# A change to a kernel

A Trainium2 kernel in raw Bass. Each change is traced through the code before it is run; then its result is given, and at the end why.

## The inputs

From the reference program:

~~~python
kernel_name = 'mk_flamingo_gated_d2_seqx_r8_606c4e'
~~~

The reference program's inputs, by name, type and shape:

~~~text
x: float32 [128, 64, 128]
ctx_1024: float32 [128, 64, 128]
mask_1x1xSxS2_ff0: float32 [1, 1, 64, 64]
mask_BxS2_bk1: bool [128, 64]
g_xattn: float32 [2]
g_ffn: float32 [2]
L0_xattn_Wq: float32 [128, 128]
L0_xattn_bq: float32 [128]
L0_xattn_Wk: float32 [128, 128]
L0_xattn_bk: float32 [128]
L0_xattn_Wv: float32 [128, 128]
L0_xattn_bv: float32 [128]
L0_xattn_Wo: float32 [128, 128]
L0_xattn_bo: float32 [128]
L0_ffn_router_w: float32 [8, 128]
L0_ffn_w_fc: float32 [8, 128, 512]
L0_ffn_b_fc: float32 [8, 512]
L0_ffn_w_proj: float32 [8, 512, 128]
L0_ffn_b_proj: float32 [8, 128]
L1_xattn_Wq: float32 [128, 128]
L1_xattn_bq: float32 [128]
L1_xattn_Wk: float32 [128, 128]
L1_xattn_bk: float32 [128]
L1_xattn_Wv: float32 [128, 128]
L1_xattn_bv: float32 [128]
L1_ffn_W1: float32 [512, 128]
L1_ffn_b1: float32 [512]
L1_ffn_W2: float32 [128, 512]
L1_ffn_b2: float32 [128]
~~~

## The kernel

This version passes the check below. Parts that the changes do not touch are left out, as marked.

~~~python
from contextlib import ExitStack
import concourse.bass as bass
from concourse import mybir
ALU = mybir.AluOpType
ACT = mybir.ActivationFunctionType
AX_X = mybir.AxisListType.X
F32 = mybir.dt.float32
F32R = mybir.dt.float32r
BF16 = mybir.dt.bfloat16
U8 = mybir.dt.uint8
U32 = mybir.dt.uint32
P = 128
BATCH, SEQ, DM = 128, 64, 128
NTOK = BATCH * SEQ
TILES = NTOK // P
QUAD = 4
SUPERS = TILES // QUAD
ST = QUAD * P
HEADS, DH = 16, 8
GROUPS = HEADS // 2
VW = 9
VB = 2 * GROUPS * VW
FMAX = 3.4028234663852886e38
LN_EPS = 1e-5
Q_SLOTS = (0, 0, 1, 1, 0, 2, 1, 2)
K_SLOTS = (0, 1, 0, 1, 2, 0, 2, 1)
# ... lines 27 to 42 stand in the diff
    ctx_t = sb("a_ctx_t", [P, 2, ST // SEQ, 2, SEQ], F32)
    qk = sb("a_qk", [P, 2, 2, ST], F32)
    parts = sb("a_parts", [P, 2, 2, 3, ST], BF16)
    stack = sb("a_stack", [P, 2, 2, GROUPS, ST], BF16)
    VALL = QUAD * 2 * VB
    vals = [sb(f"a_vals{u}", [P, VALL + SEQ], F32) for u in range(2)]
    probs = sb("a_probs", [P, 4, GROUPS, 2, SEQ], F32)
# ... lines 50 to 53 left out
    heads_t = sb("a_heads_t", [P, P], F32)
    parked = nc.dram_tensor("a_parked", (2, 2, 3, P, ST), BF16, kind="Internal").ap()
    ps_s = [ctx.enter_context(nc.psum_tensor(f"a_ps_s{j}", [P, GROUPS, SEQ], F32)) for j in range(2)]
    ps_pt = [ctx.enter_context(nc.psum_tensor(f"a_ps_pt{j}", [P, 4, P], F32)) for j in range(2)]
# ... lines 58 to 67 stand in the diff
    xt_sb, ct_sb = sem("a_xt_sb"), sem("a_ct_sb")
    q_ps, k_ps, qk_sb = sem("a_q_ps"), sem("a_k_ps"), sem("a_qk_sb")
    hi_cut, hi_off, mid_cut, split = (sem(f"a_{n}") for n in ("hi_cut", "hi_off", "mid_cut", "split"))
    parts_parked = sem("a_parts_parked")
    stacked = sem("a_stacked")
    v_ps, v_sb = sem("a_v_ps"), sem("a_v_sb")
    s_ps, s_sb = sem("a_s_ps"), sem("a_s_sb")
    top_ready, shifted, p_ready = sem("a_top_ready"), sem("a_shifted"), sem("a_p_ready")
    pt_ps, pt_sb = sem("a_pt_ps"), sem("a_pt_sb")
    o_ps, rsum_ready, o_sb = sem("a_o_ps"), sem("a_rsum_ready"), sem("a_o_sb")
# ... lines 78 to 86 stand in the diff
            step(i * 2 + 2, 0)
        for s in range(SUPERS - 3, SUPERS + 1):
            step(s, s % 2)
    def hold(eng):
        eng.sem_inc(held, 1)
    def known(n):
        return isinstance(n, int)
    def there(n, count):
        return not known(n) or 0 <= n < count
    def later(n, least):
        return not known(n) or n >= least
# ... lines 98 to 118 stand in the diff
                sp.dma_start(ctx_in[:, 1 - u], ctx_view[:, bass.ds(nxt * QUAD, QUAD), :]).then_inc(loaded, 16)
            nxt = s + 1
            if there(nxt, SUPERS):
                if later(nxt, 1):
                    sp.wait_ge(stacked, nxt * 512)
                    hold(sp)
                if later(nxt, 2):
                    sp.wait_ge(s_ps, (nxt - 1) * QUAD)
                    hold(sp)
                sp.wait_ge(parts_parked, nxt * 16 + 16)
                hold(sp)
                for x in range(2):
                    for slot, part in enumerate((Q_SLOTS, K_SLOTS)[x]):
# ... lines 132 to 135 left out
            nxt = s + 2
            if there(nxt, SUPERS):
                sp.wait_ge(split, nxt + 1)
                hold(sp)
                if later(nxt, 2):
                    sp.wait_ge(stacked, nxt * 512 - 512)
                    hold(sp)
                sp.dma_start(parked[u].rearrange("x r p t -> p x r t"), parts[:, u]).then_inc(parts_parked, 16)
        sweep(sp, step)
    @block.gpsimd
    def _(pool):
        for u in range(2):
            pool.memset(vals[u][:], 0.0).then_inc(consts, 1)
        pool.wait_ge(consts, 2)
        for u in range(2):
            for j in range(2):
# ... lines 152 to 158 stand in the diff
        def step(s, u):
            if there(s + 1, SUPERS):
                n = s + 1
                pool.wait_ge(xn_ready, n * QUAD + QUAD)
                xs = x_sb[:, bass.ds(n * QUAD, QUAD), :]
                pool.tensor_tensor(xs, xs, bo[:].unsqueeze(1).broadcast_to([P, QUAD, DM]), ALU.add)\
                    .then_inc(bo_added, 1)
            n = s + 2
            for j in range(QUAD):
                t = s * QUAD + j
                if j == 2 and there(n, SUPERS):
                    pool.wait_ge(hi_cut, n * 2 + 2)
                    pool.tensor_tensor(qk[:, u], qk[:, u], parts[:, u, :, 0, :], ALU.subtract).then_inc(hi_off, 1)
                if j == 3 and there(n, SUPERS):
                    pool.wait_ge(mid_cut, n + 1)
                    pool.tensor_tensor(parts[:, u, :, 2, :], qk[:, u], parts[:, u, :, 1, :],
                                       ALU.subtract).then_inc(split, 1)
                if there(t, TILES):
                    pool.wait_ge(top_ready, t + 1)
                    p = probs[:, j].rearrange("p g j k -> p (g j) k")
                    pool.tensor_tensor(p, p, top[:, j].unsqueeze(2).broadcast_to([P, HEADS, SEQ]),
                                       ALU.subtract).then_inc(shifted, 1)
# ... lines 181 to 187 stand in the diff
                t = s * QUAD + j
                if there(t - 2, TILES):
                    if later(t - 2, 2):
                        act.wait_ge(o_ps, t - 3)
# ... lines 192 to 195 left out
                if there(n, SUPERS) and j == 3:
                    act.wait_ge(hi_off, n + 1)
                    act.activation(parts[:, u, :, 1, :], qk[:, u], ACT.Copy).then_inc(mid_cut, 1)
                if there(t - 1, TILES):
                    act.wait_ge(shifted, t)
                    act.activation(probs[:, (j + 3) % 4], probs[:, (j + 3) % 4], ACT.Exp).then_inc(p_ready, 1)
                if there(t - 3, TILES):
                    act.wait_ge(ot_ps, t - 2)
                    act.activation(heads_t[:], ps_y[:, 0, :], ACT.Copy).then_inc(ot_sb, 1)
                if there(n, SUPERS) and j == 0:
# ... lines 206 to 210 left out
                    act.activation(ctx_t[:, u], ps_1[1][:].rearrange("p (b k) -> p b k", k=SEQ).unsqueeze(2)
                                   .broadcast_to([P, ST // SEQ, 2, SEQ]), ACT.Copy).then_inc(ct_sb, 1)
                if there(n, SUPERS) and j == 1:
                    if later(n, 2):
                        act.wait_ge(split, n - 1)
                        act.wait_ge(parts_parked, n * 16 - 16)
                    for x, ps, bias in ((0, q_ps, bq), (1, k_ps, bk)):
                        act.wait_ge(ps, n + 1)
# ... lines 219 to 228 stand in the diff
                t = s * QUAD + j
                if there(t - 2, TILES):
                    pe.wait_ge(p_ready, t - 1)
                    for h in range(2):
# ... lines 233 to 239 left out
                if there(t, TILES):
# ... lines 241 to 244 left out
                    hold(pe)
                    for gr in range(GROUPS):
                        for h in range(2):
                            for b in range(2):
                                at = slice(P * j + SEQ * b, P * j + SEQ * b + SEQ)
# ... lines 250 to 260 left out
                if there(n, SUPERS) and j == 0:
# ... lines 262 to 269 left out
                    pe.wait_ge(loaded, n * 16 + 16)
                    for k in range(QUAD):
                        mm = pe.transpose(ps_1[1][:, P * k:P * k + P], ctx_in[:, u, k, :], ident[:])
                    mm.then_inc(ct_ps, 1)
                if there(n, SUPERS) and j == 1:
                    pe.wait_ge(xt_sb, n + 1)
                    pe.matmul(ps_1[0][:], wq[:], xn_t[:], start=True, stop=True).then_inc(q_ps, 1)
# ... lines 277 to 282 stand in the diff
                        else:
                            pe.wait_ge(v_sb, nv * 4)
                        for b in range(4):
                            mm = pe.matmul(ps_1[h][:, P * b:P * b + P],
                                           ctx_t[:, 1 - u, 4 * h + b].rearrange("p a k -> p (a k)"), wv[:],
                                           start=True, stop=True)
                        mm.then_inc(v_ps, 1)
                if there(t - 2, TILES):
# ... lines 291 to 296 left out
                    for gr in range(GROUPS):
# ... lines 298 to 300 left out
                        rhs = vv[:, c:c + 2 * VB].rearrange("p (b w) -> p b w", b=2)[:, :, 0:SEQ] if \
                            c + 2 * VB <= VALL + SEQ else None
                        if rhs is None:
                            rhs = vv[:, c - 2 * VB + VB + SEQ:c + VB + SEQ].rearrange(
                                "p (b w) -> p b w", b=2)[:, :, VB - SEQ:VB]
                        mm = pe.matmul(ps_o[:, :, 2 * VW * gr:2 * VW * gr + SEQ], probs_t[:, j % 2, gr, :],
                                       rhs, start=True, stop=True)
                    mm.then_inc(o_ps, 1)
                if there(t - 3, TILES):
                    pe.wait_ge(ot_sb, t - 2)
                    pe.matmul(ps_y[:, 1, :], heads_t[:], wo[:], start=True, stop=True).then_inc(y_ps, 1)
# ... lines 312 to 319 stand in the diff
                if there(t - 3, TILES):
                    dve.wait_ge(o_ps, t - 2)
                    if later(t - 3, 1):
                        dve.wait_ge(ot_ps, t - 3)
                    for b in range(2):
                        o = ps_o[SEQ * b:SEQ * b + SEQ, b, 0:VB].rearrange("p (h w) -> p h w", w=VW)
                        dve.reciprocal(rsum[SEQ * b:SEQ * b + SEQ, :], o[:, :, DH]).then_inc(rsum_ready, 1)
                    for b in range(2):
                        rows = slice(SEQ * b, SEQ * b + SEQ)
                        o = ps_o[rows, b, 0:VB].rearrange("p (h w) -> p h w", w=VW)
                        dve.wait_ge(rsum_ready, t * 2 - 5 + b)
                        dve.tensor_tensor(heads[rows], o[:, :, 0:DH],
                                          rsum[rows, :].unsqueeze(2).broadcast_to([SEQ, HEADS, DH]),
                                          ALU.mult).then_inc(o_sb, 1)
                if there(t - 4, TILES):
# ... lines 335 to 338 left out
                    dve.scalar_tensor_tensor(out=xs, in0=ps_y[:, 1, :], scalar=tg[:, 0:1], in1=xs,
                                             op0=ALU.mult, op1=ALU.add).then_inc(x_out, 1)
                    if j % 2:
                        for k in range(2):
                            dve.wait_ge(x_out, t - 4 + k)
                            tile = t - 5 + k
                            xs = x_sb[:, bass.ds(tile, 1), :].rearrange("p a c -> p (a c)")
                            dve.bn_stats(stats[:, bass.ds(tile, 1), :].rearrange("p a c -> p (a c)"), xs)\
                                .then_inc(stats_out, 1)
                n = s + 3
                if there(n, SUPERS) and j == 1:
                    if later(n, 1):
                        dve.wait_ge(xt_ps, n)
                    for k in range(QUAD):
                        tile = n * QUAD + k
                        xs = x_sb[:, bass.ds(tile, 1), :].rearrange("p a c -> p (a c)")
                        dve.tensor_scalar(xn[:, k, :], xs, mean[:, bass.ds(tile, 1)], rstd[:, bass.ds(tile, 1)],
# ... lines 356 to 361 stand in the diff
                            dve.wait_ge(o_ps, (nv - 1) * QUAD)
                        for r in range(2):
                            rows = slice(64 * r, 64 * r + 64)
                            out = vals[1 - u][rows, 4 * VB * h:4 * VB * h + 4 * VB].rearrange(
                                "p (n g w) -> p n g w", n=4, g=GROUPS)[:, :, :, VW * r:VW * r + DH]
                            src = ps_1[h][rows, :].rearrange("p (n g w) -> p n g w", n=4, g=GROUPS)
                            bias = bv[rows, :].rearrange("p (g w) -> p g w", g=GROUPS)
                            dve.tensor_tensor(out, src[:, :, :, DH * r:DH * r + DH],
                                              bias[:, :, DH * r:DH * r + DH].unsqueeze(1)
                                              .broadcast_to([64, 4, GROUPS, DH]), ALU.add).then_inc(v_sb, 1)
                if there(t, TILES):
# ... lines 373 to 375 left out
                    for h in range(2):
                        dve.scalar_tensor_tensor(
                            out=probs[:, j, :, h, :], in0=ps_s[h][:], scalar=DH ** -0.5,
                            in1=mask[:].unsqueeze(1).broadcast_to([P, GROUPS, SEQ]),
                            op0=ALU.mult, op1=ALU.subtract).then_inc(s_sb, 1)
# ... lines 381 to 387 stand in the diff
    with eng.Fori(0, (SUPERS - peeled - 2) // 2) as i:
        step(i * 2 + peeled, 0)
        step(i * 2 + peeled + 1, 1)
    for s in range(SUPERS - 2, SUPERS + 2):
        step(s, s % 2)
def there(n, count):
    return not isinstance(n, int) or 0 <= n < count
def later(n, least):
    return not isinstance(n, int) or n >= least
def row(x, tile):
    return x[:, bass.ds(tile, 1), :].rearrange("p a c -> p (a c)")
def layer1_attention(nc, ctx, d, g, sb, sem):
    x_sb, ident, tg = g["x_sb"], g["ident"], g["tanh_gates"]
    stats, mean, rstd = g["stats"], g["mean"], g["rstd"]
    wq = sb("c_wq", [P, DM], F32)
    bq = sb("c_bq", [P, 1], F32)
# ... lines 404 to 415 left out
    gain = sb("c_gain", [P, 2, QUAD], F32)
    probs_t = sb("c_probs_t", [P, QUAD, P], F32)
    def bank(name):
        return ctx.enter_context(nc.psum_tensor(name, [P, QUAD, P], F32))
    ps_x, ps_q, ps_pt = (bank(f"c_ps_{n}") for n in ("x", "q", "pt"))
    ps_s, ps_o = ([bank(f"c_ps_{n}{u}") for u in range(2)] for n in "so")
    w_in, m_in, held, terms, mask_ready = (sem(f"c_{n}") for n in ("w_in", "m_in", "held", "terms", "mask_ready"))
# ... lines 423 to 425 left out
    pt_ps, pt_sb, o_ps, gain_step, x_out, stats_out = (
        sem(f"c_{n}") for n in ("pt_ps", "pt_sb", "o_ps", "gain_step", "x_out", "stats_out"))
    def hold(eng):
        eng.sem_inc(held, 1)
    block = ctx.enter_context(nc.Block())
    @block.sync
    def _(sp):
        sp.dma_start(wq[:], d["L1_xattn_Wq"]).then_inc(w_in, 16)
        sp.dma_start(bq[:], d["L1_xattn_bq"].rearrange("(p a) -> p a", a=1)).then_inc(w_in, 16)
# ... lines 435 to 456 left out
    def _(pool):
        def normalise(n):
# ... lines 459 to 461 left out
            pool.tensor_tensor(xn[:], x_sb[:, four, :], mean[:, four].unsqueeze(2).broadcast_to([P, QUAD, DM]),
                               ALU.subtract).then_inc(x_less, 1)
            pool.wait_ge(x_less, n + 1)
            pool.tensor_tensor(xn[:], xn[:], rstd[:, four].unsqueeze(2).broadcast_to([P, QUAD, DM]),
                               ALU.mult).then_inc(xn_ready, 1)
# ... lines 467 to 474 left out
        pool.memset(term_q[32:33, 0:SEQ], 1.0).then_inc(terms, 1)
        pool.memset(term_q[64:65, SEQ:P], 1.0).then_inc(terms, 1)
# ... lines 477 to 489 left out
    def _(act):
        act.wait_ge(w_in, 32)
        def step(s, u):
# ... lines 493 to 498 left out
            if there(n, SUPERS):
# ... lines 500 to 502 left out
                act.activation(q[:], ps_q[:].rearrange("p a b -> p (a b)"), ACT.Identity, bias=bq[:, 0:1]).then_inc(q_sb, 1)
# ... lines 504 to 516 left out
    def _(pe):
        pe.wait_ge(w_in, 32)
# ... lines 519 to 563 left out
        sweep(pe, step, peeled=4)
    @block.vector
    def _(dve):
        dve.wait_ge(w_in, 32)
        def step(s, u):
            if there(s - 1, SUPERS):
                dve.wait_ge(p_ready, s * 4)
                dve.reciprocal(gain[:, 1 - u], rsum[:, 1 - u]).then_inc(gain_step, 1)
                dve.wait_ge(gain_step, s * 2 - 1)
                dve.tensor_scalar(gain[:, 1 - u], gain[:, 1 - u], tg[:, 2:3], None, ALU.mult).then_inc(gain_step, 1)
            if there(s, SUPERS):
                dve.wait_ge(s_ps, s + 1)
                if later(s, 2):
                    dve.wait_ge(p_ready, s * 4 - 4)
                dve.tensor_reduce(ntop[:, u], ps_s[u][:], AX_X, ALU.max).then_inc(top_step, 1)
                dve.wait_ge(top_step, s + 1)
                dve.tensor_scalar(ntop[:, u], ntop[:, u], -1.0, None, ALU.mult).then_inc(top_ready, 1)
            p = s - 2
            if there(p, SUPERS):
                dve.wait_ge(gain_step, p * 2 + 2)
                dve.wait_ge(o_ps, p + 1)
                for k in range(QUAD):
                    xs = row(x_sb, p * QUAD + k)
                    dve.scalar_tensor_tensor(out=xs, in0=ps_o[u][:, k], scalar=gain[:, u, k:k + 1], in1=xs,
                                             op0=ALU.mult, op1=ALU.add).then_inc(x_out, 1)
                for k in range(QUAD):
                    dve.wait_ge(x_out, p * 4 + 1 + k)
                    tile = p * QUAD + k
                    dve.bn_stats(row(stats, tile), row(x_sb, tile)).then_inc(stats_out, 1)
                four = bass.ds(p * QUAD, QUAD)
                for e, op in enumerate((ALU.max, ALU.min)):
                    dve.tensor_reduce(g["ext"][:, e, four], x_sb[:, four, :], AX_X, op).then_inc(stats_out, 1)
# ... lines 596 to 598 left out
HID = 512
CHUNKS = HID // P
def layer1_ffn(nc, ctx, d, g, sb, sem):
    x_sb, ident, tg = g["x_sb"], g["ident"], g["tanh_gates"]
    mean, rstd = g["mean"], g["rstd"]
# ... lines 604 to 606 left out
    wq = [sb(f"d_wq{n}", [P, CHUNKS, P], BF16) for n in range(2)]
# ... lines 608 to 625 left out
    def qscale(dve, q, amax, namin, step, at):
        def then(ins, wait=True):
            nonlocal at
            at += 1
            ins.then_inc(step, 1)
            if wait:
                dve.wait_ge(step, at)
# ... lines 633 to 642 left out
    def bank(name, dt=F32):
        return ctx.enter_context(nc.psum_tensor(name, [P, CHUNKS, P], dt))
# ... lines 645 to 653 left out
    def hold(eng):
        eng.sem_inc(held, 1)
# ... lines 656 to 661 left out
    def _(sp):
        sp.dma_start(w1[:], d["L1_ffn_W1"].rearrange("(a p) c -> p a c", p=P)).then_inc(w_in, 16)
        sp.dma_start(w2[:], d["L1_ffn_W2"].rearrange("c (a p) -> c a p", p=P)).then_inc(w_in, 16)
        sp.dma_start(b1[:], d["L1_ffn_b1"].rearrange("(a p) -> p a", p=P), allow_slow_non_contiguous=True).then_inc(w_in, 16)
        sp.dma_start(b2[:], d["L1_ffn_b2"].partition_broadcast(P)).then_inc(w_in, 16)
# ... lines 667 to 673 left out
    def _(pool):
        pool.tensor_copy(ident16[:], ident[:]).then_inc(id16, 1)
        pool.wait_ge(w_in, 64)
        pool.tensor_scalar(b2[:], b2[:], tg[:, 3:4], None, ALU.mult).then_inc(id16, 1)
        pool.wait_ge(peak_ready, 4)
        pool.partition_all_reduce(peaks[:], peak[:], P, bass.bass_isa.ReduceOp.max).then_inc(peaks_ready, 1)
        def step(s, u):
            n = s + 2
            if there(n, SUPERS):
# ... lines 683 to 685 left out
                pool.tensor_tensor(xq32[:, u], x_sb[:, four, :], mean[:, four].unsqueeze(2).broadcast_to([P, QUAD, DM]),
                                   ALU.subtract).then_inc(x_less, 1)
                pool.wait_ge(x_less, n + 1)
                pool.tensor_tensor(xq32[:, u], xq32[:, u], rstd[:, four].unsqueeze(2).broadcast_to([P, QUAD, DM]),
                                   ALU.mult).then_inc(n_ready, 1)
# ... lines 691 to 695 left out
        with pool.Fori(0, SUPERS) as s:
            xs = x_sb[:, bass.ds(s * QUAD, QUAD), :]
            pool.tensor_tensor(xs, xs, b2[:].unsqueeze(1).broadcast_to([P, QUAD, DM]), ALU.add).then_inc(b2_added, 1)
    @block.scalar
    def _(act):
# ... lines 701 to 728 left out
    def _(pe):
# ... lines 730 to 770 left out
    def _(dve):
        for e in range(2):
            dve.tensor_tensor(ext[:, e], ext[:, e], mean[:], ALU.subtract).then_inc(ext_ready, 1)
        dve.wait_ge(ext_ready, 2)
        for e in range(2):
            dve.tensor_tensor(ext[:, e], ext[:, e], rstd[:], ALU.mult).then_inc(ext_ready, 1)
        dve.wait_ge(ext_ready, 4)
        dve.tensor_scalar(ext[:, 1], ext[:, 1], -1.0, None, ALU.mult).then_inc(ext_ready, 1)
# ... lines 779 to 781 left out
        dve.wait_ge(w_in, 64)
# ... lines 783 to 786 left out
        at = qscale(dve, qs[0], peaks[:, 0:1], peaks[:, 1:2], qstep, 0)
        dve.tensor_scalar(wscale[:], peaks[:, 2:4], 1.0 / 127.0, 1e-8, ALU.mult, ALU.max).then_inc(qstep, 1)
        dve.wait_ge(qstep, at + 1)
        dve.reciprocal(winv[:], wscale[:]).then_inc(qstep, 1)
# ... lines 791 to 822 left out
        at = qscale(dve, qs[1], hps[:, 0:1], hps[:, 1:2], qstep, at)
# ... lines 824 to 852 left out
EXPERTS = 8
RT = ST
REGION = NTOK + RT
# ... lines 856 to 859 left out
def mixture(nc, ctx, d, g, sb, sem):
    tokens_to = nc.dram_tensor("m_rows", (EXPERTS * REGION + SPARE * RT, RW), F32, kind="Internal").ap()
    results = nc.dram_tensor("m_results", (2 * NTOK + PADDED * RT, DM), F32, kind="Internal").ap()
# ... lines 863 to 874 left out
def route(nc, ctx, d, g, sem, tokens_to, wall, ball, tables, ends):
    x_sb, ident, tg, mean, rstd = g["x_sb"], g["ident"], g["tanh_gates"], g["mean"], g["rstd"]
    def sb(name, shape, dt):
        return ctx.enter_context(nc.sbuf_tensor(name, shape, dt))
    CT = 2 * QUAD
    NCH = TILES // CT
# ... lines 881 to 887 left out
    TE = [P, CT, EXPERTS]
    logits, work, first, second = (sb(f"r_{n}", TE, F32) for n in ("logits", "work", "first", "second"))
# ... lines 890 to 893 left out
    gate = sb("r_gate", [P, 2, CT], F32)
    place = sb("r_place", [P, 2, CT], F32)
    place_u = sb("r_place_u", [P, 2, TILES], U32)
    before = sb("r_before", [P, P], BF16)
# ... lines 898 to 902 left out
    end = sb("r_end", [P, EXPERTS], F32)
# ... lines 904 to 913 left out
    wk, wv = (sb(f"r_w{n}", [P, DM], F32) for n in "kv")
    bk = sb("r_bk", [P, 1], F32)
    bv = sb("r_bv", [P, DM], F32)
    ctx_in = sb("r_ctx_in", [P, 2, QUAD, DM], F32)
# ... lines 918 to 920 left out
    def bank(name, shape, dt=F32):
        return ctx.enter_context(nc.psum_tensor(name, shape, dt))
# ... lines 923 to 937 left out
    def hold(eng):
        eng.sem_inc(held, 1)
    def padding(eng, n, first):
        for columns, src in ((slice(0, DM), zeros[:].unsqueeze(1).broadcast_to([P, RT // P, DM])),
                             (slice(DM, RW), pad[:, n])):
            eng.dma_start(tokens_to[bass.ds(first, RT), columns].rearrange("(p r) w -> p r w", p=P), src)\
                .then_inc(padded, 16)
    def padding_of(eng, e):
        end = eng.value_load(ends[0:1, e:e + 1], min_val=e * REGION, max_val=e * REGION + NTOK)
# ... lines 947 to 955 left out
    with nc.Block() as block:
        @block.sync
        def _(sp):
# ... lines 959 to 980 left out
            ctx_view = d["ctx_1024"].rearrange("(a b) s c -> (b s) a c", b=2)
# ... lines 982 to 1002 left out
        def _(pool):
            pool.memset(before[:], 1.0).then_inc(consts, 1)
            pool.memset(ones[:], 1.0).then_inc(consts, 1)
            pool.memset(pad[:], 0.0).then_inc(consts, 1)
            pool.memset(zeros[:], 0.0).then_inc(consts, 1)
            pool.wait_ge(consts, 4)
            pool.affine_select(out=before[:], in_=before[:], compare_op=ALU.is_gt, fill=0.0, base=0,
                               pattern=[[1, P]], channel_multiplier=-1).then_inc(consts, 1)
            pool.iota(pad[:, :, :, 0], pattern=[[RT, PADDED], [1, RT // P]], base=2 * NTOK, channel_multiplier=RT // P,
                      allow_small_or_imprecise_dtypes=True).then_inc(consts, 1)
            pool.iota(order[:], pattern=[[0, CT], [-1, EXPERTS]], base=EXPERTS, channel_multiplier=0,
                      allow_small_or_imprecise_dtypes=True).then_inc(consts, 1)
            pool.iota(tnum[:], pattern=[[1, ETILES]], base=0, channel_multiplier=0,
                      allow_small_or_imprecise_dtypes=True).then_inc(consts, 1)
            pool.iota(base[:], pattern=[[REGION, EXPERTS]], base=0, channel_multiplier=0,
                      allow_small_or_imprecise_dtypes=True).then_inc(consts, 1)
# ... lines 1019 to 1023 left out
            for t in range(TILES):
                if t % CT == 0:
                    pool.wait_ge(copied, t // CT + 1)
                    pool.wait_ge(place_ready, (t // CT + 1) * 2)
# ... lines 1028 to 1031 left out
            pool.wait_ge(sent, 32 * TILES)
        @block.scalar
        def _(act):
# ... lines 1035 to 1051 left out
            def step(c, u):
                n = c + 1
                def keys(half):
# ... lines 1055 to 1062 left out
                    act.activation(keys_t[:, half], ps_k[:].rearrange("p a b -> p (a b)"), ACT.Identity,
                                   bias=bk[:, 0:1]).then_inc(k_sb, 1)
# ... lines 1065 to 1068 left out
                if there(c, NCH):
                    act.wait_ge(diff, c + 1)
                    act.activation(gate[:, 1], pick[:], ACT.Exp).then_inc(ratio, 1)
# ... lines 1072 to 1075 left out
                if there(n, NCH):
                    act.wait_ge(xn_ready, n * CT + CT)
# ... lines 1078 to 1093 left out
        def _(pe):
            pe.wait_ge(w_in, 16)
# ... lines 1096 to 1100 left out
            pe.wait_ge(consts, 5)
            pe.wait_ge(kv_in, 64)
            pe.wait_ge(bias_sb, 2)
            def step(c, u):
# ... lines 1105 to 1123 left out
                if there(n, NCH):
                    for half in range(2):
                        pe.wait_ge(xn_ready, n * CT + QUAD * half + QUAD)
# ... lines 1127 to 1149 left out
        def _(dve):
            STEPS = 31
            def wide(x):
                return x.unsqueeze(2).broadcast_to(TE)
            def step(c, u):
                n = c + 1
                if there(n, NCH):
# ... lines 1157 to 1159 left out
                    for k in range(CT):
                        tile = n * CT + k
                        dve.tensor_scalar(xn[:, 1 - u, k], row(x_sb, tile), mean[:, bass.ds(tile, 1)],
                                          rstd[:, bass.ds(tile, 1)], ALU.subtract, ALU.mult).then_inc(xn_ready, 1)
                def values_of(half):
# ... lines 1165 to 1168 left out
                    dve.tensor_tensor(values[:, half], ps_v[half][:], bv[:].unsqueeze(1).broadcast_to([P, QUAD, DM]),
                                      ALU.add).then_inc(v_raw, 1)
# ... lines 1171 to 1175 left out
                at = 0
                def then(ins):
                    nonlocal at
                    at += 1
                    ins.then_inc(step_done, 1)
                    dve.wait_ge(step_done, c * STEPS + at)
                    hold(dve)
# ... lines 1183 to 1195 left out
                then(dve.tensor_tensor(chosen[:], first[:], second[:], ALU.add))
                dve.sem_inc(chosen_ready, 1)
                dve.tensor_tensor(pick[:], top[:, 1], top[:, 0], ALU.subtract).then_inc(diff, 1)
# ... lines 1199 to 1202 left out
                hold(dve)
                counts = [ps_cn[:, a:a + 1, :].rearrange("p a (t e) -> p (a t) e", e=EXPERTS) for a in range(2)]
                then(dve.tensor_copy(total[:].rearrange("p e t -> p t e"), counts[1]))
                then(dve.tensor_tensor_scan(upto[:].rearrange("p e t -> p (e t)"), resets[:].rearrange("p e t -> p (e t)"),
                                            total[:].rearrange("p e t -> p (e t)"), 0.0, ALU.mult, ALU.add))
                then(dve.tensor_tensor(upto[:], upto[:], wide_e(end[:]), ALU.add))
                then(dve.tensor_copy(end[:], upto[:, :, CT - 1]))
                then(dve.tensor_tensor(upto[:], upto[:], total[:], ALU.subtract))
                then(dve.tensor_tensor(work[:], counts[0], upto[:].rearrange("p e t -> p t e"), ALU.add))
                dve.wait_ge(ratio, c + 1)
                hold(dve)
                then(dve.tensor_scalar(gate[:, 0], gate[:, 1], 1.0, None, ALU.add))
                then(dve.reciprocal(gate[:, 0], gate[:, 0]))
                then(dve.tensor_scalar(gate[:, 0], gate[:, 0], tg[:, 1:2], None, ALU.mult))
                then(dve.tensor_tensor(gate[:, 1], gate[:, 1], gate[:, 0], ALU.mult))
                for k, hot in enumerate((first, second)):
                    then(dve.tensor_copy(rows[:, bass.ds(c * CT, CT), k, DM + 1], gate[:, k]))
                    then(dve.tensor_tensor(hot[:], hot[:], work[:], ALU.mult))
                    then(dve.tensor_reduce(place[:, k], hot[:], AX_X, ALU.add))
                    then(dve.tensor_copy(place_u[:, k, bass.ds(c * CT, CT)], place[:, k]))
                    dve.sem_inc(place_ready, 1)
                assert at == STEPS, at
                dve.wait_ge(hi_done, c + 1)
                parts = wall[:, bass.ds(c, 1)].rearrange("p a (k w) n -> p (a k) w n", w=2)
                dve.tensor_tensor(parts[:, :, 1], raw[:, u], parts[:, :, 0].bitcast(F32), ALU.subtract).then_inc(lo_done, 1)
            def wide_e(x):
                return x.unsqueeze(2).broadcast_to([P, EXPERTS, CT])
            dve.wait_ge(consts, 9)
            dve.wait_ge(ids, 4)
            dve.wait_ge(kv_in, 64)
            dve.memset(resets[:], 1.0).then_inc(consts, 1)
            dve.wait_ge(consts, 10)
            dve.memset(resets[:, :, 0], 0.0).then_inc(consts, 1)
            dve.tensor_copy(end[:], base[:]).then_inc(consts, 1)
            dve.wait_ge(consts, 12)
            chunks(dve, step)
            at = NCH * STEPS
            def then(ins):
                nonlocal at
                at += 1
                ins.then_inc(step_done, 1)
                dve.wait_ge(step_done, at)
            dve.tensor_copy(ends[:], end[0:1, :]).then_inc(ends_ready, 1)
# ... lines 1246 to 1261 left out
def experts(nc, ctx, d, g, sem, tokens_to, results, wall, ball, tables):
    ident = g["ident"]
    def sb(name, shape, dt):
        return ctx.enter_context(nc.sbuf_tensor(name, shape, dt))
# ... lines 1266 to 1288 left out
    def hold(eng):
        eng.sem_inc(held, 1)
    def tiles(eng, step):
# ... lines 1292 to 1299 left out
    with nc.Block() as block:
        @block.sync
        def _(sp):
            def step(t, u):
                n = t + 3
                if there(n, ETILES):
# ... lines 1306 to 1313 left out
                    first = sp.value_load(tables[0:1, 0, bass.ds(n, 1)], min_val=0,
# ... lines 1315 to 1348 left out
        def _(pool):
# ... lines 1350 to 1370 left out
        def _(act):
# ... lines 1372 to 1408 left out
        def _(pe):
            def step(t, u):
                n, m = t + 1, t + 2
                def up(c):
# ... lines 1413 to 1418 left out
                    at = slice(P * c, P * c + P)
# ... lines 1420 to 1423 left out
                    pe.matmul(ps_h[c % 2][:], w_up[:, v, 0, at], xt[:, v, 1], start=False, stop=True).then_inc(h_ps, 1)
                def down(c):
# ... lines 1426 to 1430 left out
                    at = slice(P * c, P * c + P)
# ... lines 1432 to 1457 left out
        def _(dve):
            def step(t, u):
                n, m = t + 1, t + 2
                def split(c):
# ... lines 1462 to 1466 left out
                    dve.tensor_tensor(hp[:, c, 1], h[:, c % 2], hp[:, c, 0].bitcast(F32),
                                      ALU.subtract).then_inc(h_lo, 1)
                if there(n, ETILES):
                    split(0)
                if there(m, ETILES):
# ... lines 1472 to 1480 left out
                    dve.tensor_tensor(xt[:, u, 1], ps_x[:].rearrange("p r t -> p (r t)"),
                                      xt[:, u, 0].bitcast(F32), ALU.subtract).then_inc(xt_lo, 1)
# ... lines 1483 to 1487 left out
def gather(nc, ctx, d, g, sem, results):
    x_sb, stats = g["x_sb"], g["stats"]
# ... lines 1490 to 1492 left out
    added, x_out, stats_out, held = sem("f_added"), sem("f_x_out"), sem("f_stats_out"), sem("f_held")
    view = results[0:2 * NTOK, :].rearrange("(t p k) c -> p t k c", p=P, k=2)
    with nc.Block() as block:
        @block.sync
        def _(sp):
# ... lines 1498 to 1503 left out
        def _(pool):
            for s in range(SUPERS):
                u = s % SLOTS
                pool.wait_ge(two_in[u], 16 * (s // SLOTS + 1))
                pool.tensor_tensor(two[:, u, :, 0], two[:, u, :, 0], two[:, u, :, 1], ALU.add).then_inc(added, 1)
        @block.vector
        def _(dve):
            with dve.Fori(0, SUPERS // SLOTS) as i:
                for u in range(SLOTS):
                    s = i * SLOTS + u
                    xs = x_sb[:, bass.ds(s * QUAD, QUAD), :]
                    dve.wait_ge(added, s + 1)
                    dve.tensor_tensor(xs, xs, two[:, u, :, 0], ALU.add).then_inc(x_out, 1)
                    dve.wait_ge(x_out, s + 1)
# ... lines 1518 to 1538 stand in the diff
        pool.wait_ge(ident_step, 1)
        pool.affine_select(out=ident[:], in_=ident[:], compare_op=ALU.not_equal, fill=1.0, base=0,
# ... lines 1541 to 1582 stand in the diff
    @block.sync
# ... lines 1584 to 1591 stand in the diff
            "x_sb": whole.enter_context(nc.sbuf_tensor("x_sb", [P, TILES, DM], F32)),
            "stats": whole.enter_context(nc.sbuf_tensor("stats", [P, TILES, 6], F32)),
            "mean": whole.enter_context(nc.sbuf_tensor("mean", [P, TILES], F32)),
            "rstd": whole.enter_context(nc.sbuf_tensor("rstd", [P, TILES], F32)),
            "ext": whole.enter_context(nc.sbuf_tensor("ext", [P, 2, TILES], F32)),
            "uid": 0,
# ... lines 1598 to 1613 stand in the diff
        "L0_xattn_Wo", "L0_xattn_bo", "L0_ffn_router_w", "L0_ffn_w_fc", "L0_ffn_b_fc", "L0_ffn_w_proj",
        "L0_ffn_b_proj", "L1_xattn_Wq", "L1_xattn_bq", "L1_xattn_Wk", "L1_xattn_bk", "L1_xattn_Wv",
        "L1_xattn_bv", "L1_ffn_W1", "L1_ffn_b1", "L1_ffn_W2", "L1_ffn_b2"]
def kernel(**inputs):
# ... lines 1618 to 1623 left out
    for name in _INS:
        a = _np.ascontiguousarray(inputs[name])
        arrays[f"in_{name}_dram"] = a
        d[name] = nc.dram_tensor(f"in_{name}_dram", a.shape, _mybir.dt.from_np(a.dtype), kind="ExternalInput").ap()
    d["out"] = nc.dram_tensor("out_dram", (BATCH, SEQ, DM), F32, kind="ExternalOutput").ap()
# ... lines 1629 to 1631 left out
~~~

## The check

Each version is built for the chip and then run in the instruction-level simulator with its race detector on. The run must end, and the outputs must be finite and agree with the reference within bounds. A version can fail by a data race, a semaphore race, a deadlock, NaN or inf, wrong values, a read of memory that it has not written, or a refusal by the build. The simulator fills memory that was never written with NaN and refuses most reads of bytes that still belong to an earlier tile. The race detector takes semaphore waits and drains, with what follows from them, as order. Queue order serves between TensorE's matmuls and transposes, except in the row-tile case below; on another engine it does not order a compute instruction's write after an earlier compute instruction's read, whatever the distance. It also counts as data races, when nothing orders them, two engines on one PSUM bank and 32-partition quadrant, reads included; two matmuls from different row tiles of one tiling mode into one bank and quadrant; and two Pool instructions in which different Q7 cores both read or both write the same 16 partitions, the cores being counted from each operand's start partition. A wait on an engine's compute instruction covers its earlier compute instructions. Most reads of SBUF or PSUM bytes last written under another tensor's name are refused, padding included.

## Change 1, to the kernel above

~~~diff
--- before.py
+++ after.py
@@ -27,16 +27,10 @@
 def layer0_attention(nc, ctx, d, g, sb, sem):
     x_sb = g["x_sb"]
     ident, tg = g["ident"], g["tanh_gates"]
-    wq = sb("a_wq", [P, DM], F32)
-    wk = sb("a_wk", [P, DM], F32)
-    wv = sb("a_wv", [P, DM], F32)
-    wo = sb("a_wo", [P, DM], F32)
-    bq = sb("a_bq", [P, 1], F32)
-    bk = sb("a_bk", [P, 1], F32)
-    bv = sb("a_bv", [P, DM], F32)
-    bo = sb("a_bo", [P, DM], F32)
-    mask = sb("a_mask", [P, SEQ], F32)
-    ctx_in = sb("a_ctx_in", [P, 2, QUAD, DM], F32)
+    wq, wk, wv, wo, bq, bk, bv, bo, mask, ctx_in = (
+        g["layer0"][n] for n in ("wq", "wk", "wv", "wo", "bq", "bk", "bv", "bo", "mask", "ctx_in"))
+    qk_in, w_in, loaded, x_in = (g["layer0"][n] for n in ("qk_in", "w_in", "loaded", "x_in"))
+    scales = g["layer0"]["scales"]
     stats, mean, rstd = g["stats"], g["mean"], g["rstd"]
     xn = sb("a_xn", [P, QUAD, DM], F32)
     xn_t = sb("a_xn_t", [P, ST], F32)
@@ -58,10 +52,8 @@
     ps_1 = [ctx.enter_context(nc.psum_tensor(f"a_ps_1{j}", [P, ST], F32)) for j in range(2)]
     ps_o = ctx.enter_context(nc.psum_tensor("a_ps_o", [P, 2, 256], F32))
     ps_y = ctx.enter_context(nc.psum_tensor("a_ps_y", [P, 4, P], F32))
-    w_in = sem("a_w_in")
     held = sem("a_held")
     consts = sem("a_consts")
-    loaded = sem("a_loaded")
     xn_ready = sem("a_xn_ready")
     bo_added = sem("a_bo_added")
     xt_ps, ct_ps = sem("a_xt_ps"), sem("a_ct_ps")
@@ -78,9 +70,10 @@
     ot_ps, ot_sb = sem("a_ot_ps"), sem("a_ot_sb")
     y_ps, x_out, stats_out = sem("a_y_ps"), sem("a_x_out"), sem("a_stats_out")
     ctx_view = d["ctx_1024"].rearrange("(a b) s c -> (b s) a c", b=2)
-    N_W = 12
-    def sweep(eng, step):
+    def sweep(eng, step, before_first=None):
         for s in range(-3, 1):
+            if s == 0 and before_first:
+                before_first()
             step(s, s % 2)
         with eng.Fori(0, (SUPERS - 4) // 2) as i:
             step(i * 2 + 1, 1)
@@ -98,21 +91,11 @@
     block = ctx.enter_context(nc.Block())
     @block.sync
     def _(sp):
-        for dst, src in ((wq, "L0_xattn_Wq"), (wk, "L0_xattn_Wk"), (wv, "L0_xattn_Wv"), (wo, "L0_xattn_Wo")):
-            sp.dma_start(dst[:], d[src]).then_inc(w_in, 16)
-        for dst, src in ((bq, "L0_xattn_bq"), (bk, "L0_xattn_bk")):
-            sp.dma_start(dst[:], d[src].rearrange("(p a) -> p a", a=1)).then_inc(w_in, 16)
-        for dst, src in ((bv, "L0_xattn_bv"), (bo, "L0_xattn_bo")):
-            sp.dma_start(dst[:], d[src].partition_broadcast(P)).then_inc(w_in, 16)
-        for b in range(2):
-            sp.dma_start(mask[SEQ * b:SEQ * b + SEQ, :],
-                         d["mask_1x1xSxS2_ff0"].rearrange("a b q k -> (a b q) k")).then_inc(w_in, 16)
         def step(s, u):
             nxt = s + 3
-            if there(nxt, SUPERS):
-                if later(nxt, 1):
-                    sp.wait_ge(loaded, nxt * 16)
-                    hold(sp)
+            if there(nxt, SUPERS) and later(nxt, 1):
+                sp.wait_ge(loaded, nxt * 16)
+                hold(sp)
                 if later(nxt, 2):
                     sp.wait_ge(ct_ps, nxt - 1)
                     hold(sp)
@@ -152,7 +135,7 @@
                 ones = vals[u][64 * j:64 * j + 64, 0:VALL].rearrange("p (n w) -> p n w", w=2 * VW)
                 pool.memset(ones[:, :, VW * j + DH], 1.0).then_inc(consts, 1)
         pool.wait_ge(consts, 6)
-        pool.wait_ge(w_in, 16 * 10)
+        pool.wait_ge(w_in, 16 * 6)
         pool.tensor_scalar(mask[:], mask[:], FMAX, None, ALU.mult).then_inc(consts, 1)
         pool.tensor_scalar(bo[:], bo[:], tg[:, 0:1], None, ALU.mult).then_inc(consts, 1)
         pool.wait_ge(consts, 8)
@@ -181,7 +164,7 @@
         sweep(pool, step)
     @block.scalar
     def _(act):
-        act.wait_ge(w_in, 16 * 10)
+        act.wait_ge(qk_in, 64)
         def step(s, u):
             n = s + 2
             for j in range(QUAD):
@@ -219,10 +202,10 @@
                         act.activation(qk[:, u, x], ps_1[x][:], ACT.Identity, bias=bias[:, 0:1]).then_inc(qk_sb, 1)
                         act.activation(parts[:, u, x, 0], ps_1[x][:], ACT.Identity, bias=bias[:, 0:1])\
                             .then_inc(hi_cut, 1)
-        sweep(act, step)
+        sweep(act, step, lambda: scales_on_act(act, scales, 1))
     @block.tensor
     def _(pe):
-        pe.wait_ge(w_in, 16 * 10)
+        pe.wait_ge(qk_in, 64)
         def step(s, u):
             n, nv = s + 2, s + 1
             for j in range(QUAD):
@@ -277,6 +260,8 @@
                     pe.wait_ge(ct_sb, n + 1)
                     pe.matmul(ps_1[1][:], wk[:], ctx_t[:, u, :, 0, :], start=True, stop=True).then_inc(k_ps, 1)
                 if there(nv, SUPERS) and j == 2:
+                    if not later(nv, 1):
+                        pe.wait_ge(w_in, 16 * 6)
                     for h in range(2):
                         if there(n, SUPERS):
                             pe.wait_ge(hi_cut, n * 2 + 1 + h)
@@ -312,8 +297,15 @@
         sweep(pe, step)
     @block.vector
     def _(dve):
-        dve.wait_ge(w_in, 16 * 10)
-        dve.wait_ge(consts, 8)
+        def other_scales():
+            for n, (first, end) in enumerate(X_LOADS):
+                for t in range(max(first, FIRST), end):
+                    if t == first:
+                        dve.wait_ge(x_in[n], 16)
+                    dve.bn_stats(stats[:, t], x_sb[:, t]).then_inc(scales["stats_out"], 1)
+            scales_on_dve(dve, g, scales, 1, slice(FIRST, TILES))
+            dve.wait_ge(scales["done"], 2)
+            dve.wait_ge(consts, 8)
         def step(s, u):
             for j in range(QUAD):
                 t = s * QUAD + j
@@ -356,6 +348,9 @@
                                           ALU.subtract, ALU.mult).then_inc(xn_ready, 1)
                 nv = s + 1
                 if there(nv, SUPERS) and j == 3:
+                    if not later(nv, 1):
+                        dve.wait_ge(consts, 6)
+                        dve.wait_ge(w_in, 16 * 6)
                     for h in range(2):
                         dve.wait_ge(v_ps, nv * 2 + h + 1)
                         if later(nv, 2):
@@ -381,7 +376,7 @@
                     dve.wait_ge(s_sb, t * 2 + 2)
                     dve.tensor_reduce(top[:, j], probs[:, j].rearrange("p g j k -> p (g j) k"),
                                       AX_X, ALU.max).then_inc(top_ready, 1)
-        sweep(dve, step)
+        sweep(dve, step, other_scales)
 def sweep(eng, step, peeled=2):
     for s in range(-2, peeled):
         step(s, s % 2)
@@ -1518,21 +1513,43 @@
                     for k in range(QUAD):
                         tile = s * QUAD + k
                         dve.bn_stats(row(stats, tile), row(x_sb, tile)).then_inc(stats_out, 1)
+FIRST = 3 * QUAD
+X_LOADS = [(t, t + QUAD) for t in range(0, FIRST, QUAD)] + [(t, t + 13) for t in range(FIRST, TILES, 13)]
 def setup(nc, ctx, d, g, sb, sem):
     x_sb, stats, ident, tg = g["x_sb"], g["stats"], g["ident"], g["tanh_gates"]
-    CHUNKS = 8
-    CT = TILES // CHUNKS
+    w = g["layer0"] = {n: sb(f"a_{n}", [P, DM], F32) for n in ("wq", "wk", "wv", "wo", "bv", "bo")}
+    w.update({n: sb(f"a_{n}", [P, 1], F32) for n in ("bq", "bk")})
+    w["mask"] = sb("a_mask", [P, SEQ], F32)
+    w["ctx_in"] = sb("a_ctx_in", [P, 2, QUAD, DM], F32)
+    w.update({n: sem(f"a_{n}") for n in ("qk_in", "w_in", "loaded")})
+    x_in = w["x_in"] = [sem(f"x_in{n}") for n in range(len(X_LOADS))]
+    scales = w["scales"] = scale_buffers(sb, sem, "first")
+    gates_in, ident_step, gates_ready = sem("gates_in"), sem("ident_step"), sem("gates_ready")
     x_view = d["x"].rearrange("(a b) s c -> (b s) a c", b=2)
-    x_in = [sem(f"x_in{n}") for n in range(CHUNKS)]
-    gates_in, ident_step, gates_ready = sem("gates_in"), sem("ident_step"), sem("gates_ready")
-    stats_out = sem("stats_out")
+    ctx_view = d["ctx_1024"].rearrange("(a b) s c -> (b s) a c", b=2)
     block = ctx.enter_context(nc.Block())
     @block.sync
     def _(sp):
-        for n in range(CHUNKS):
-            sp.dma_start(x_sb[:, CT * n:CT * n + CT, :], x_view[:, CT * n:CT * n + CT, :]).then_inc(x_in[n], 16)
-        for n, (name, at) in enumerate((("g_xattn", 0), ("g_ffn", 0), ("g_xattn", 1), ("g_ffn", 1))):
-            sp.dma_start(tg[:, n:n + 1], d[name][at:at + 1].partition_broadcast(P)).then_inc(gates_in, 16)
+        def load_x(n):
+            first, end = X_LOADS[n]
+            sp.dma_start(x_sb[:, first:end, :], x_view[:, first:end, :]).then_inc(x_in[n], 16)
+        for n in range(FIRST // QUAD):
+            load_x(n)
+        sp.dma_start(w["ctx_in"][:, 0], ctx_view[:, 0:QUAD, :]).then_inc(w["loaded"], 16)
+        for n, name in enumerate(("g_xattn", "g_ffn")):
+            sp.dma_start(tg[:].rearrange("p (l k) -> p k l", k=2)[:, n], d[name].partition_broadcast(P))\
+                .then_inc(gates_in, 16)
+        for n in "qk":
+            sp.dma_start(w["w" + n][:], d["L0_xattn_W" + n]).then_inc(w["qk_in"], 16)
+            sp.dma_start(w["b" + n][:], d["L0_xattn_b" + n].rearrange("(p a) -> p a", a=1)).then_inc(w["qk_in"], 16)
+        for n in "vo":
+            sp.dma_start(w["w" + n][:], d["L0_xattn_W" + n]).then_inc(w["w_in"], 16)
+            sp.dma_start(w["b" + n][:], d["L0_xattn_b" + n].partition_broadcast(P)).then_inc(w["w_in"], 16)
+        for b in range(2):
+            sp.dma_start(w["mask"][SEQ * b:SEQ * b + SEQ, :],
+                         d["mask_1x1xSxS2_ff0"].rearrange("a b q k -> (a b q) k")).then_inc(w["w_in"], 16)
+        for n in range(FIRST // QUAD, len(X_LOADS)):
+            load_x(n)
     @block.gpsimd
     def _(pool):
         pool.memset(ident[:], 0.0).then_inc(ident_step, 1)
@@ -1541,42 +1558,55 @@
                            pattern=[[-1, P]], channel_multiplier=1).then_inc(ident_step, 1)
     @block.scalar
     def _(act):
-        act.wait_ge(gates_in, 64)
+        scales_on_act(act, scales, 0)
+        act.wait_ge(gates_in, 32)
         act.activation(tg[:], tg[:], ACT.Tanh).then_inc(gates_ready, 1)
     @block.vector
     def _(dve):
-        for t in range(TILES):
-            if t % CT == 0:
-                dve.wait_ge(x_in[t // CT], 16)
-            dve.bn_stats(stats[:, t], x_sb[:, t]).then_inc(stats_out, 1)
+        for n in range(FIRST // QUAD):
+            dve.wait_ge(x_in[n], 16)
+            for t in range(*X_LOADS[n]):
+                dve.bn_stats(stats[:, t], x_sb[:, t]).then_inc(scales["stats_out"], 1)
+        scales_on_dve(dve, g, scales, 0, slice(0, FIRST))
+def scale_buffers(sb, sem, name):
+    room = {n: sb(f"ln_{n}_{name}", [P, TILES], F32) for n in ("diff", "var")}
+    room.update({n: sem(f"ln_{n}_{name}") for n in ("stats_out", "step", "var_ready", "std_ready", "done")})
+    return room
+def scales_on_dve(dve, g, room, nth, tiles):
+    stats, mean, rstd = (g[n][:, tiles] for n in ("stats", "mean", "rstd"))
+    diff, var = room["diff"][:, tiles], room["var"][:, tiles]
+    step = room["step"]
+    if nth or tiles.stop < TILES:
+        dve.wait_ge(room["stats_out"], tiles.stop)
+    dve.tensor_tensor(mean, stats[:, :, 1], stats[:, :, 4], ALU.add).then_inc(step, 1)
+    dve.tensor_tensor(diff, stats[:, :, 1], stats[:, :, 4], ALU.subtract).then_inc(step, 1)
+    dve.tensor_tensor(var, stats[:, :, 2], stats[:, :, 5], ALU.add).then_inc(step, 1)
+    dve.wait_ge(step, nth * 6 + 1)
+    dve.tensor_scalar(mean, mean, 0.5, None, ALU.mult).then_inc(step, 1)
+    dve.wait_ge(step, nth * 6 + 2)
+    dve.tensor_tensor(diff, diff, diff, ALU.mult).then_inc(step, 1)
+    dve.wait_ge(step, nth * 6 + 3)
+    dve.tensor_scalar(var, var, 1.0 / DM, LN_EPS, ALU.mult, ALU.add).then_inc(step, 1)
+    dve.wait_ge(step, nth * 6 + 6)
+    dve.scalar_tensor_tensor(out=var, in0=diff, scalar=0.25, in1=var,
+                             op0=ALU.mult, op1=ALU.add).then_inc(room["var_ready"], 1)
+    dve.wait_ge(room["std_ready"], nth + 1)
+    dve.reciprocal(rstd, var).then_inc(room["done"], 1)
+def scales_on_act(act, room, nth, tiles=None):
+    tiles = tiles or (slice(0, FIRST), slice(FIRST, TILES))[nth]
+    act.wait_ge(room["var_ready"], nth + 1)
+    act.activation(room["var"][:, tiles], room["var"][:, tiles], ACT.Sqrt).then_inc(room["std_ready"], 1)
 def layernorm_scales(nc, ctx, d, g, sb, sem):
-    stats, mean, rstd = g["stats"], g["mean"], g["rstd"]
-    uid = g["uid"] = g["uid"] + 1
-    diff = sb(f"ln_diff{uid}", [P, TILES], F32)
-    var = sb(f"ln_var{uid}", [P, TILES], F32)
-    step, var_ready, std_ready = sem(f"ln_step{uid}"), sem(f"ln_var_ready{uid}"), sem(f"ln_std_ready{uid}")
-    done = sem(f"ln_done{uid}")
+    g["uid"] = g["uid"] + 1
+    room = scale_buffers(sb, sem, g["uid"])
+    every = slice(0, TILES)
     block = ctx.enter_context(nc.Block())
     @block.vector
     def _(dve):
-        dve.tensor_tensor(mean[:], stats[:, :, 1], stats[:, :, 4], ALU.add).then_inc(step, 1)
-        dve.tensor_tensor(diff[:], stats[:, :, 1], stats[:, :, 4], ALU.subtract).then_inc(step, 1)
-        dve.tensor_tensor(var[:], stats[:, :, 2], stats[:, :, 5], ALU.add).then_inc(step, 1)
-        dve.wait_ge(step, 1)
-        dve.tensor_scalar(mean[:], mean[:], 0.5, None, ALU.mult).then_inc(step, 1)
-        dve.wait_ge(step, 2)
-        dve.tensor_tensor(diff[:], diff[:], diff[:], ALU.mult).then_inc(step, 1)
-        dve.wait_ge(step, 3)
-        dve.tensor_scalar(var[:], var[:], 1.0 / DM, LN_EPS, ALU.mult, ALU.add).then_inc(step, 1)
-        dve.wait_ge(step, 6)
-        dve.scalar_tensor_tensor(out=var[:], in0=diff[:], scalar=0.25, in1=var[:],
-                                 op0=ALU.mult, op1=ALU.add).then_inc(var_ready, 1)
-        dve.wait_ge(std_ready, 1)
-        dve.reciprocal(rstd[:], var[:]).then_inc(done, 1)
+        scales_on_dve(dve, g, room, 0, every)
     @block.scalar
     def _(act):
-        act.wait_ge(var_ready, 1)
-        act.activation(var[:], var[:], ACT.Sqrt).then_inc(std_ready, 1)
+        scales_on_act(act, room, 0, every)
 def store_x(nc, ctx, d, g, sb, sem):
     stored = sem("stored")
     block = ctx.enter_context(nc.Block())
@@ -1584,8 +1614,8 @@
     def _(sp):
         sp.dma_start(d["out"].rearrange("(a b) s c -> (b s) a c", b=2), g["x_sb"][:]).then_inc(stored, 16)
         sp.wait_ge(stored, 16)
-STAGES = (layernorm_scales, layer0_attention, layernorm_scales, mixture,
-          layernorm_scales, layer1_attention, layernorm_scales, layer1_ffn)
+STAGES = ((setup, layer0_attention), (layernorm_scales, mixture),
+          (layernorm_scales, layer1_attention), (layernorm_scales, layer1_ffn))
 def flamingo(nc, d, stages=None):
     with ExitStack() as whole:
         g = {
@@ -1598,16 +1628,18 @@
             "ident": whole.enter_context(nc.sbuf_tensor("ident", [P, P], F32)),
             "tanh_gates": whole.enter_context(nc.sbuf_tensor("tanh_gates", [P, 4], F32)),
         }
-        for stage in (setup, *(stages or STAGES)):
-            with ExitStack() as ctx:
+        for group in stages or STAGES:
+            with ExitStack() as shared:
                 def sb(name, shape, dt):
-                    return ctx.enter_context(nc.sbuf_tensor(name, shape, dt))
+                    return shared.enter_context(nc.sbuf_tensor(name, shape, dt))
                 def sem(name):
-                    stage_sems.append(nc.alloc_semaphore(name=name))
-                    return stage_sems[-1]
-                stage_sems = []
-                stage(nc, ctx, d, g, sb, sem)
-            nc.clear_and_free_semaphores(stage_sems)
+                    group_sems.append(nc.alloc_semaphore(name=name))
+                    return group_sems[-1]
+                group_sems = []
+                for stage in group:
+                    with ExitStack() as ctx:
+                        stage(nc, ctx, d, g, sb, sem)
+            nc.clear_and_free_semaphores(group_sems)
             nc.all_engine_barrier()
 _INS = ["x", "ctx_1024", "mask_1x1xSxS2_ff0", "mask_BxS2_bk1", "g_xattn", "g_ffn",
         "L0_xattn_Wq", "L0_xattn_bq", "L0_xattn_Wk", "L0_xattn_bk", "L0_xattn_Wv", "L0_xattn_bv",
~~~

### Trace

1. The diff, in order.
 - Layer 0 takes weights, mask, `ctx_in` and four semaphore entries from `g["layer0"]`; its own `w_in` and `loaded` go.
 - `sweep` gains `before_first`, called before `step(0)`.
 - SP loses its weight loads and the first `ctx_in` load.
 - Pool waits `w_in` 96. Act and PE wait `qk_in` 64. PE waits `w_in` 96 before the first value matmul.
 - DVE drops its opening waits, gains `other_scales`, and waits `consts` 6 and `w_in` 96 before the first value add.
 - `setup` loads x in 7 pieces plus weights, with gates in two DMAs, and makes scales for tiles 0 to 11.
 - The layernorm code is split into helpers with slices.
 - Stages are grouped; SBUF from `sb` and semaphores live for a group.

2. Load totals. `FIRST` is 12. `X_LOADS` is (0,4), (4,8), (8,12), (12,25), (25,38), (38,51), (51,64): all 64 tiles, one semaphore each. `qk_in` gets Wq, bq, Wk, bk: 4 × 16 = 64. `w_in` gets Wv, bv, Wo, bo and two mask halves: 96. `gates_in` gets 32. Every wait asks for the full total, as the Trainium skill's DMA page requires, so no partial count can be mistaken for landed data.

3. Gate layout. `tg[:].rearrange("p (l k) -> p k l", k=2)[:, n]` gives columns 0 and 2 for n=0, and 1 and 3 for n=1. The old order was xattn0, ffn0, xattn1, ffn1, so the columns agree. Shape is [128, 2] on both sides. The destination's last dimension steps by 2. Would the build refuse it? The skill's DMA page says a strided last dimension lowers to one descriptor per element, which is slow but legal: 256 elements in all. The `b1` load carries `allow_slow_non_contiguous=True` for a strided DRAM source, so the builder has some check; whether it covers this small SBUF side is not printed. This stays a residual risk.

4. First `ctx_in` load. SP at s=-3 has nxt=0; `later(0, 1)` is false, so it does nothing. Setup wrote `ctx_in[:, 0]`, and the old slot was 1-u with u=-3%2=1, also 0. At s=-2, nxt=1: wait `loaded` 16, load slot 1. At nxt=2: wait 32 and `ct_ps` 1. PE for n=0 waits 16 and reads slot u=0. In the loop both predicates are true for symbolic values. Counts hold to nxt=15.

5. First scales. DVE does 12 `bn_stats`, waiting `x_in[n]` 16 each piece, then `stats_out` 12 since `tiles.stop` is 12. Step increments: mean 1, diff 2, var 3, halved mean 4, square 5, scaled var 6. The waits 1, 2, 3, 6 match. Act waits `var_ready` 1, then DVE waits `std_ready` 1. Act's tanh comes after its Sqrt, waiting only on its own DMAs. No circle.

6. Second scales. `other_scales` skips the first three entries, whose ranges are empty, and does tiles 12 to 63 with waits at 12, 25, 38 and 51. `stats_out` reaches 12+52=64, the wait's value. Step waits are 7, 8, 9, 12; the second call's increments bring exactly 7 to 12. `var_ready` 2, `std_ready` 2, `done` 2 match.

7. Does any normalisation need tiles past 11 before this? DVE reads quad n=s+3: s=-3, -2, -1 read quads 0, 1, 2, tiles 0 to 11. Quad 3 comes at s=0, after `wait_ge(scales["done"], 2)`. The new mean is covered by the step 12 wait. Closed.

8. Could `other_scales` deadlock? DVE at s=-1 waits `xt_ps` 2 and `v_ps` 1, 2. PE's value matmuls at s=-1 wait `hi_cut` 3, 4, from Act's step -1, j=1. Act's step -1 then needs `hi_off` 2 and `mid_cut` leads to `split`; Pool supplies `hi_off` after `hi_cut` 4, and its opening wait there is `xn_ready` 4. Nothing needs DVE's step 0. So Act finishes step -1, reaches `scales_on_act`, and waits `var_ready` 2, which DVE gives after its own step -1. The four late x loads need no compute engine. `consts` 8 needs only Pool and `w_in`. It closes.

9. Removed waits, by reader. Act reads `bq`, `bk`: `qk_in` 64. PE reads `wq`, `wk` under the same wait; `wv` first at s=-1, j=2 after `w_in` 96; `wo` at t=3, later on PE. DVE reads `bv` after `w_in` 96 and writes `vals` after `consts` 6. Can 6 be met by the mask or bo increments? Pool issues those only after its own `consts` 6, so 6 means the six memsets. DVE first reads `mask` at t=0, after `consts` 8. PE's zero columns in `vals` have DVE's step 0 `s_sb` and Act's `p_ready` ahead of the t=0 product; that DVE stream already passed `consts` 8. Pool's own reads come after its waits.

10. Late x loads against in-place adds. Pool adds bo to quad 3 at s=2 after `xn_ready` 16, which DVE raises after the statistics and normalisation of tiles 12 to 15. The last quad, 15, at s=14 waits 64. DVE's next-layer `bn_stats` overwrites `stats` after the second reduction's reads, whose step increments were waited for; tiles 0 to 11 were likewise waited for in setup. No write overtakes a read.

11. Block boundaries. Between setup and layer 0, and between scales and their consumer, the clear and explicit `all_engine_barrier` are gone, leaving the exit of `nc.Block()`. DVE's last `rstd` in setup, Pool's `ident` and Act's `tg` cross that exit without new waits. Does the exit order them? The body of Block is not printed. The mixture runs route, experts and gather in consecutive Blocks, with the table that DVE fills in route read by SP in experts, which is in keeping with an exit that drains and joins. DMAs still in flight have their own waits in steps 2, 4 and 6.

12. Names and room. Scale names `first` and 1, 2, 3 are distinct. Shared buffers add 512 bytes per partition beside each later stage; growth is small. Layer 0 keeps the same weights. Semaphores from two stages now coexist, adding five for scales and a few loads, and the printed layer 0 list stays far under 256. Slices in `scales_on_dve` have shapes [128,12], [128,52] or [128,64], all SBUF on DVE or Act. The full-range call skips `stats_out` because `nth` is 0 and stop is 64, so it cannot wait for increments that never come.

13. Forecast. No race, circle or unwritten read follows from the printed lines. The riskiest new access is DVE's use of `mean` and `rstd` for quad 3, closed by `dve.wait_ge(scales["done"], 2)` with the step 12 wait. What remains are the strided gate destination and the Block exit. A pass is expected.

Verdict before the run: it passes the check (chance of passing: 82 in 100).

### Result

The version was refused by the build.

~~~text
ValueError: Your last dimension for tanh_gates ap.ap=[[4, 128], [2, 2]] isn't contiguous! This results in O(n) DMAs for 1 element each. Fix or silence with `dma_start(..., allow_slow_non_contiguous=True)` or `with nc.allow_non_contiguous_dma(reason=...)`, which add [1, 1] padding
  line 1661, in kernel: flamingo(nc, d)
  line 1641, in flamingo: stage(nc, ctx, d, g, sb, sem)
  line 1531, in setup: @block.sync
  line 1540, in _: sp.dma_start(tg[:].rearrange("p (l k) -> p k l", k=2)[:, n], d[name].partition_broadcast(P))\
~~~

## Trying a fix

Step 3 left this as a risk: the refused `[2, 2]` is the step of 2 over two columns of `tanh_gates`, whose `[4, 128]` is its row. Without the allowance that the message names, both DMAs need contiguous destinations; a staging tensor, unlike permuted columns, leaves every reader alone. Tanh can do the interleaving.

~~~diff
--- before.py
+++ after.py
@@ -1526,4 +1526,5 @@
     scales = w["scales"] = scale_buffers(sb, sem, "first")
     gates_in, ident_step, gates_ready = sem("gates_in"), sem("ident_step"), sem("gates_ready")
+    gates = sb("gates_raw", [P, 2, 2], F32)
     x_view = d["x"].rearrange("(a b) s c -> (b s) a c", b=2)
     ctx_view = d["ctx_1024"].rearrange("(a b) s c -> (b s) a c", b=2)
@@ -1538,5 +1539,5 @@
         sp.dma_start(w["ctx_in"][:, 0], ctx_view[:, 0:QUAD, :]).then_inc(w["loaded"], 16)
         for n, name in enumerate(("g_xattn", "g_ffn")):
-            sp.dma_start(tg[:].rearrange("p (l k) -> p k l", k=2)[:, n], d[name].partition_broadcast(P))\
+            sp.dma_start(gates[:, n], d[name].partition_broadcast(P))\
                 .then_inc(gates_in, 16)
         for n in "qk":
@@ -1561,5 +1562,5 @@
         scales_on_act(act, scales, 0)
         act.wait_ge(gates_in, 32)
-        act.activation(tg[:], tg[:], ACT.Tanh).then_inc(gates_ready, 1)
+        act.activation(tg[:].rearrange("p (l k) -> p k l", k=2), gates[:], ACT.Tanh).then_inc(gates_ready, 1)
     @block.vector
     def _(dve):
~~~

Each DMA now writes two adjacent elements of `gates_raw` per partition, and Act reads them after the full `gates_in` count of 32. The output view puts xattn in columns 0 and 2 and ffn in 1 and 3, as the readers expect. The staging tensor adds 16 bytes per partition before padding. The larger risk is a fault that the early refusal hid, at the new Block boundary or in the shared SBUF total. Chance of passing: 82 in 100.

The patched version was refused by the build.

~~~text
AssertionError: ran out of SBUF while allocating tensor r_values (dt.float32[128, 2, 4, 128]); need 4096B, have 3744B (base=225600, top=229344)
  line 1642, in flamingo: stage(nc, ctx, d, g, sb, sem)
  line 865, in mixture: route(nc, inner, d, g, sem, tokens_to, wall, ball, tables, ends)
  line 915, in route: values = sb("r_values", [P, 2, QUAD, DM], F32)
  line 873, in sb: return ctx.enter_context(nc.sbuf_tensor(name, shape, dt))
~~~

### A second try, on top of the first

The first fault is gone: the build passes the gate loads and layer 0 and shows one it hid. `r_values` takes 2 × 4 × 128 × 4 = 4096 bytes per partition, with 229344 - 225600 = 3744 left, 352 short. Change 1 grouped `(layernorm_scales, mixture)` and made `sb` allocate on `shared`. So `diff` and `var`, [128, 64] F32 and 256 bytes each, stay allocated beneath the mixture, where they used to be freed first. Releasing those 512 bytes leaves 4256 and restores the room of the passing kernel. Only `setup` has to share its scale buffers with the next stage. Splitting the groups would also free them but would undo the merge. Placing them on the stage's own `ctx` keeps it, and cures the same growth in both layer 1 groups.

~~~diff
--- before.py
+++ after.py
@@ -1600,5 +1600,7 @@
 def layernorm_scales(nc, ctx, d, g, sb, sem):
     g["uid"] = g["uid"] + 1
-    room = scale_buffers(sb, sem, g["uid"])
+    def own(name, shape, dt):
+        return ctx.enter_context(nc.sbuf_tensor(name, shape, dt))
+    room = scale_buffers(own, sem, g["uid"])
     every = slice(0, TILES)
     block = ctx.enter_context(nc.Block())
~~~

The later stages start from the same SBUF base as in the passing kernel, so every later tensor should fit, `r_values` with 160 bytes to spare. The next stage may now reuse the bytes of `diff` and `var` after only the exit of the Block; the mixture appears to rely on that exit between its own parts. Remaining risks are that ordering, the semaphore total with five more alive, and faults only a run can show. Chance of passing: 84 in 100.

The patched version passed the check.

The run confirms that `gates_raw` satisfies the contiguity rule, that releasing `diff` and `var` with their stage leaves room for the mixture, and that its reuse of their bytes after the Block exit passes the race detector; the patched version was not run on a chip. The patch cures both faults for the check. It keeps the two gate DMAs and the grouping, adds a small staging tensor, and takes back only the longer life of `diff` and `var` in `layernorm_scales`. The body of the Block exit is not printed, so the order across it rests on the run and not on lines that can be read here.

## Why change 1 failed

The rule in the first message is that a DMA's last dimension must be contiguous unless the call or its context allows otherwise. Before the change, `tg[:, n:n + 1]` wrote one column per DMA, so no strided run arose.

The second rule is that a stage's tensors must fit beside everything still allocated around it. Before the change each stage had its own `ExitStack`, which returned the two scale buffers of `layernorm_scales` before the mixture allocated. With `sb` bound to `shared`, they outlived their stage although `mean` and `rstd`, its results, have tensors of their own in `g`. The first refusal came in `setup`, before any mixture tensor was allocated, and so hid this one.

On a chip. The build refuses this version, so no program exists and nothing reaches a chip.

The trace in hindsight. Step 3 went wrong. It worked out "The destination's last dimension steps by 2", then called the DMA "slow but legal: 256 elements in all", taking a statement about cost for permission. It noted the flag on the `b1` load and left the point as "a residual risk". That flag shows that the builder wants consent for a strided last dimension, and the new DMA had none. The [P, 1] loads of `bq` and `bk` pass without it, but their last dimension has one element.

Step 12 went wrong too. It counted the shared buffers at 512 bytes per partition and called the growth small, without comparing it with the space left. The second refusal shows that the mixture had less than that to spare: it fell 352 bytes short, so the passing kernel had 160 left at `r_values`. Step 13 then named only the gate destination and the Block exit as what remained. The Block exit, doubted in step 11, held in the patched version.

To carry over. When a DMA's SBUF or DRAM side is rearranged in raw Bass, as here, write out its [step, count] pairs: if the last step is above 1 and its count exceeds 1, this builder refuses it unless the call or context allows it, however few bytes move. When a change lengthens the life of a buffer, compare the added bytes with the room left in the fullest stage that it now spans; small growth is no proof of room.
